# A change to a kernel

A Trainium2 kernel in Tile for eight cores. Each change is traced through the code before it is run; then its result is given, and at the end why.

## The inputs

From the reference program:

~~~python
kernel_name = 'mk_decoder_postln_d1_seqx_r4_33bc7c'
~~~

The reference program's inputs, by name, type and shape, before any split over the cores:

~~~text
x: bfloat16 [16, 256, 256]
ctx_2048: bfloat16 [16, 77, 512]
L0_attn_Wqkv: bfloat16 [256, 768]
L0_attn_Wproj: bfloat16 [256, 256]
L0_attn_bproj: bfloat16 [256]
L0_xattn_w_qkv: bfloat16 [768, 256]
L0_xattn_w_proj: bfloat16 [256, 256]
L0_xattn_b_proj: bfloat16 [256]
L0_ffn_router_w: bfloat16 [8, 256]
L0_ffn_router_b: bfloat16 [8]
L0_ffn_gate_w: bfloat16 [8, 1024, 256]
L0_ffn_up_w: bfloat16 [8, 1024, 256]
L0_ffn_down_w: bfloat16 [8, 256, 1024]
~~~

## The kernel

This version passes the check below.

~~~python
import contextlib
import concourse.bass as bass
import concourse.tile as tile
from concourse import mybir
from concourse.libnrt import PhysicalAddress, get_dma_mask_from_physical, logical_to_physical_core_id
FP32 = mybir.dt.float32
BF16 = mybir.dt.bfloat16
U32 = mybir.dt.uint32
AF = mybir.ActivationFunctionType
ALU = mybir.AluOpType
AX = mybir.AxisListType
B = 2
N = 256
C = 256
H = 16
D = 16
NC = 77
T = 4
E = 8
F = 1024
CAP = 96
MAIN = 64
REM = 32
EPS = 1e-5
NEG = -1e30
RC_MIN, RC_MAX = 1e-25, 1e25
GROUPS = [list(range(8))]
def input_shard_spec():
    all8 = ("core_a", "core_b", "hbm")
    return {
        "x": (all8, None, None),
        "ctx_2048": (all8, None, None),
        "L0_ffn_gate_w": (all8, None, None),
        "L0_ffn_up_w": (all8, None, None),
        "L0_ffn_down_w": (all8, None, None),
    }
def first_bits(mask, n):
    out = 0
    for _ in range(n):
        low = mask & -mask
        assert low, "too few engines"
        out |= low
        mask ^= low
    return out
def bc(ap, pos, n):
    v = ap.unsqueeze(pos)
    shape = list(v.shape)
    shape[pos] = n
    return v.to_broadcast(shape)
def kernel(tc, ins, outs):
    nc = tc.nc
    ins = {k: v[tuple(slice(None) for _ in v.shape)] for k, v in ins.items()}
    x, ctx = ins["x"], ins["ctx_2048"]
    out = outs[0][:, :, :]
    wqkv, wproj, bproj = ins["L0_attn_Wqkv"], ins["L0_attn_Wproj"], ins["L0_attn_bproj"]
    wqkv2, wproj2, bproj2 = ins["L0_xattn_w_qkv"], ins["L0_xattn_w_proj"], ins["L0_xattn_b_proj"]
    rw, rb = ins["L0_ffn_router_w"], ins["L0_ffn_router_b"]
    gw, uw, dw = ins["L0_ffn_gate_w"], ins["L0_ffn_up_w"], ins["L0_ffn_down_w"]
    with contextlib.ExitStack() as ctxs, tc.sbuf_pool(name="sb", bufs=1) as sb, tc.psum_pool(name="ps", bufs=1) as ps, \
         tc.manual_schedule(engines={mybir.EngineType.PE, mybir.EngineType.Activation}):
        def tl(name, shape, dt=BF16, tag=None, bufs=1):
            return sb.tile(shape, dt, name=name, tag=tag or name, bufs=bufs)
        def bank(tag, shape, dt=FP32):
            return ps.tile(shape, dt, name=tag, tag=tag, bufs={"sc": 2, "av": 2, "m": 2}[tag])
        queue = []
        now = [0]
        def later(n, fn):
            queue.append((now[0] + n, len(queue), fn))
        def tick():
            now[0] += 1
            while True:
                due = [q for q in queue if q[0] <= now[0]]
                if not due:
                    return
                q = min(due, key=lambda q: q[:2])
                queue.remove(q)
                q[2]()
        def flush():
            while queue:
                tick()
        X_sb = tl("X_sb", [128, B, 2, C])
        x_sb = [X_sb[:, b] for b in range(B)]
        w_qkv = tl("w_qkv", [128, 2, 768])
        nc.sync.dma_start(x_sb[0], x[0].rearrange("(u p) c -> p u c", p=128))
        nc.scalar.dma_start(w_qkv[:], wqkv.rearrange("(k p) c -> p k c", p=128))
        nc.sync.dma_start(x_sb[1], x[1].rearrange("(u p) c -> p u c", p=128))
        raw = tl("raw", [128, 6144])
        gw_n = raw[:, 0:2048].rearrange("p (k c) -> p k c", c=C)
        uw_n = raw[:, 2048:4096].rearrange("p (k c) -> p k c", c=C)
        dw_n = raw[:, 4096:6144].rearrange("p (k c) -> p k c", c=F)
        nc.sync.dma_start(gw_n, gw.rearrange("e (k p) c -> p (e k) c", p=128))
        nc.scalar.dma_start(uw_n, uw.rearrange("e (k p) c -> p (e k) c", p=128))
        nc.sync.dma_start(dw_n, dw.rearrange("e (k p) c -> p (e k) c", p=128))
        w_proj = tl("w_proj", [128, 2, C])
        nc.scalar.dma_start(w_proj[:], wproj.rearrange("(k p) c -> p k c", p=128))
        bp_bc = tl("bp_bc", [128, C])
        nc.sync.dma_start(bp_bc[:], bproj.partition_broadcast(128))
        w2_n = tl("w2_n", [128, 6, C])
        nc.sync.dma_start(w2_n[:], wqkv2.rearrange("(k p) c -> p k c", p=128))
        ctx_sb = tl("ctx_sb", [NC, B, 512])
        nc.sync.dma_start(ctx_sb[:], ctx.rearrange("b m c -> m b c"))
        wp2_n = tl("wp2_n", [128, 2, C])
        nc.sync.dma_start(wp2_n[:], wproj2.rearrange("(k p) c -> p k c", p=128))
        bp2_bc = tl("bp2_bc", [128, C])
        nc.sync.dma_start(bp2_bc[:], bproj2.partition_broadcast(128))
        rw_n = tl("rw_n", [E, C])
        nc.sync.dma_start(rw_n[:], rw)
        rb_n = tl("rb_n", [1, E])
        nc.sync.dma_start(rb_n[:], rb.unsqueeze(0))
        ones = tl("ones", [128, 128])
        nc.vector.memset(ones[:], 1.0)
        warm = bank("av", [128, 512])
        for _ in range(20):
            nc.tensor.matmul(warm[:, 0:128], ones[:], ones[:], start=True, stop=True)
        ident = tl("ident", [128, 128])
        nc.gpsimd.affine_select(out=ident[:], in_=ones[:], pattern=[[-1, 128]], compare_op=ALU.is_equal,
                                fill=0.0, base=0, channel_multiplier=1)
        hmask = tl("hmask", [128, 8, 64])
        nc.gpsimd.memset(hmask[:], 1.0)
        nc.gpsimd.affine_select(out=hmask[:], in_=hmask[:], pattern=[[-16, 8], [0, 64]], compare_op=ALU.is_ge,
                                fill=0.0, base=0, channel_multiplier=1)
        nc.gpsimd.affine_select(out=hmask[:], in_=hmask[:], pattern=[[16, 8], [0, 64]], compare_op=ALU.is_ge,
                                fill=0.0, base=15, channel_multiplier=-1)
        neghalf = tl("neghalf", [128, 1], FP32)
        nc.gpsimd.memset(neghalf[:], -0.5)
        KS = [0, 56, 120, 176]
        band = tl("band", [80, 4, 64])
        nc.gpsimd.memset(band[:], 0.0)
        for j in range(4):
            off = KS[j] - 64 * j
            nc.gpsimd.affine_select(out=band[:, j, :], in_=band[:, j, :], pattern=[[1, 64]], compare_op=ALU.is_ge,
                                    fill=NEG, base=8 - off, channel_multiplier=-1)
            nc.gpsimd.affine_select(out=band[:, j, :], in_=band[:, j, :], pattern=[[-1, 64]], compare_op=ALU.is_ge,
                                    fill=NEG, base=8 + off, channel_multiplier=1)
        v1 = [tl(f"v1{b}", [128, 4, H, 17]) for b in range(B)]
        V2 = tl("V2", [128, B, 2, H, 17])
        v2 = [V2[:, b] for b in range(B)]
        ve = tl("ve", [NC, B, H, 17])
        for t_ in (v1[0][:], v1[1][:], v2[0], v2[1], ve[:]):
            nc.gpsimd.memset(t_.rearrange("p a h e -> p (a h) e")[:, :, 16:17], 1.0)
        upper = tl("upper", [128, 128])
        nc.gpsimd.affine_select(out=upper[:], in_=ones[:], pattern=[[1, 128]], compare_op=ALU.is_gt,
                                fill=0.0, base=0, channel_multiplier=-1)
        iota_e = tl("iota_e", [128, E], FP32)
        nc.gpsimd.iota(iota_e[:], pattern=[[1, E]], base=0, channel_multiplier=0, allow_small_or_imprecise_dtypes=True)
        iota_s = tl("iota_s", [128, CAP])
        nc.gpsimd.iota(iota_s[:], pattern=[[1, CAP]], base=1, channel_multiplier=0, allow_small_or_imprecise_dtypes=True)
        X1b = tl("X1b", [128, B, 2, C], FP32)
        Xh = tl("Xh", [128, B, 2, C])
        Xl = tl("Xl", [128, B, 2, C])
        x1b, xh, xl = ([t_[:, b] for b in range(B)] for t_ in (X1b, Xh, Xl))
        w_gu = tl("w_gu", [128, E, 4096])
        early = tl("early", [128, E * 2048], tag="w_dn")
        w_mine = tl("w_mine", [128, 6144])
        w2T = tl("w2T", [128, 2, 768])
        wp2T = tl("wp2T", [128, 2, C])
        rwT = tl("rwT", [128, 2, E], FP32)
        keT = tl("keT", [128, 2, B, NC])
        def ln_stats(src):
            st = tl("st", [128, 6], FP32, bufs=4)
            nc.vector.bn_stats(st[:], src)
            mv = tl("mv", [128, 2], FP32, bufs=4)
            nc.vector.bn_aggr(mv[:], st[:])
            rs = tl("rs", [128, 1], FP32, bufs=4)
            nc.vector.tensor_scalar_add(rs[:], mv[:, 1:2], EPS)
            nc.gpsimd.tensor_tensor(rs[:], rs[:], neghalf[:], op=ALU.pow)
            return mv[:, 0:1], rs[:]
        def normalise(eng, dst, src, mr):
            eng.tensor_scalar(dst, src, mr[0], mr[1], op0=ALU.subtract, op1=ALU.mult)
        def broadcast(dst, src):
            with tc.collective(replica_groups=GROUPS, shared_outs=[dst], sems=1) as cc:
                (recv,) = cc.sems
                inc = cc.remote_dma_broadcast_einops(dst, src, remote_sem=recv, repeat="R p f -> S p R f")
                cc.wait_inc(recv, inc, acquire=[dst])
        def to_rank0(cc, sem, dst, src):
            for arm in tc.SwitchCoreId([mybir.EngineType.Pool]):
                rank = arm.logical % 8
                root = logical_to_physical_core_id(arm.logical - rank, arm.node_id_4)
                pa = PhysicalAddress.from_phys(root, node_id=arm.node_id_4)
                mask = first_bits(get_dma_mask_from_physical(int(arm) % 128, root), 8)
                cc.remote_dma(dst[:, rank], src, remote_sem=sem, pid=pa.pnc, routing_id=pa.rid, dma_engine_mask=mask)
                if rank == 0:
                    cc.wait_inc(sem, 64, acquire=[dst])
        weight_tiles = {}
        def weights():
            for wi, wn in enumerate((gw_n, uw_n)):
                for k in range(2):
                    pt = bank("m", [128, 1024], BF16)
                    for f in range(8):
                        nc.tensor.transpose(pt[:, f * 128:(f + 1) * 128], wn[:, f, k * 128:(k + 1) * 128], ident[:])
                    dst = w_mine[:, wi * 2048 + k * 1024: wi * 2048 + (k + 1) * 1024]
                    (nc.scalar.copy if k else nc.vector.tensor_copy)(dst, pt[:])
                    yield
            broadcast(w_gu[:], w_mine[:, 0:4096])
            for g in range(2):
                pt = bank("m", [128, 1024], BF16)
                for f4 in range(4):
                    f = g * 4 + f4
                    for k in range(2):
                        nc.tensor.transpose(pt[:, f4 * 256 + k * 128: f4 * 256 + (k + 1) * 128],
                                            dw_n[:, k, f * 128:(f + 1) * 128], ident[:])
                dst = w_mine[:, 4096 + g * 1024: 4096 + (g + 1) * 1024]
                (nc.scalar.copy if g else nc.vector.tensor_copy)(dst, pt[:])
                yield
            w_dn = weight_tiles["dn"] = tl("w_dn", [128, E, 2048])
            broadcast(w_dn[:], w_mine[:, 4096:6144])
            yield
        def setup2():
            for b in range(B):
                nc.gpsimd.tensor_copy(ve[:, b, :, 0:16], ctx_sb[:, b, 256:512].rearrange("m (h d) -> m h d", d=16))
            for k in range(2):
                pt = bank("m", [128, 1024], BF16)
                for m in range(6):
                    nc.tensor.transpose(pt[:, m * 128:(m + 1) * 128], w2_n[:, m, k * 128:(k + 1) * 128], ident[:])
                (nc.scalar.copy if k else nc.vector.tensor_copy)(w2T[:, k, :], pt[:, 0:768])
                yield
            pt = bank("m", [128, 1024], BF16)
            for k in range(2):
                for m in range(2):
                    nc.tensor.transpose(pt[:, k * 256 + m * 128:k * 256 + (m + 1) * 128], wp2_n[:, m, k * 128:(k + 1) * 128], ident[:])
                nc.tensor.transpose(pt[:, 512 + k * 8:512 + k * 8 + 8], rw_n[:, k * 128:(k + 1) * 128], ident[0:E, 0:E])
            nc.vector.tensor_copy(wp2T[:].rearrange("p k c -> p (k c)"), pt[:, 0:512])
            nc.vector.tensor_copy(rwT[:].rearrange("p k c -> p (k c)"), pt[:, 512:528])
            yield
            pt = bank("m", [128, 1024], BF16)
            for a in range(2):
                for b in range(B):
                    o = (a * 2 + b) * 128
                    nc.tensor.transpose(pt[:, o:o + NC], ctx_sb[:, b, a * 128:(a + 1) * 128], ident[0:NC, 0:NC])
            ptv = pt[:, 0:512].rearrange("p (a b m) -> p a b m", a=2, b=2)[:, :, :, 0:NC]
            nc.vector.tensor_copy(keT[:], ptv)
            yield
        def to_T(src, xT=None):
            xT = xT or tl("xT", [128, 2, 256], bufs=2)
            pt = bank("m", [128, 2, 2, 128], BF16)
            for k in range(2):
                for u in range(2):
                    nc.tensor.transpose(pt[:, k, u, :], src[:, u, k * 128:(k + 1) * 128], ident[:])
            nc.vector.tensor_copy(xT[:], pt[:].rearrange("p k u t -> p k (u t)"))
            return xT
        def project_q(xT, w):
            q = tl("q", [128, 2, 256], bufs=2)
            pq = bank("m", [128, 2, 256])
            for a in range(2):
                for k in range(2):
                    nc.tensor.matmul(pq[:, a, :], w[:, k, a * 128:(a + 1) * 128], xT[:, k, :], start=k == 0, stop=k == 1)
            nc.scalar.copy(q[:], pq[:])
            return q
        def per_head(q, b, into=None):
            qm_t = into if into is not None else tl("qm", [128, 4096]) if b == 0 else tl("qm1", [128, 6144], tag="raw")
            qm = qm_t[:, 0:4096].rearrange("p (a h q) -> p a h q", a=2, h=8)
            for a in range(2):
                nc.vector.tensor_mul(qm[:, a].rearrange("p h (r q) -> p h r q", r=4),
                                     bc(q[:, a, :].rearrange("p (r q) -> p r q", r=4), 1, 8), bc(hmask[:], 2, 4))
            return qm
        def project_k(xT, w, kT=None):
            kT = kT or tl("kT", [128, 2, 256], bufs=2)
            pq = bank("m", [128, 2, 256])
            for a in range(2):
                for k in range(2):
                    nc.tensor.matmul(pq[:, a, :], w[:, k, 256 + a * 128:256 + (a + 1) * 128], xT[:, k, :], start=k == 0, stop=k == 1)
            nc.scalar.copy(kT[:], pq[:])
            return kT
        rcs = tl("rcs", [128, B, 4, H], FP32)
        def attn_tail(av, rc, w, resid, done):
            avv = av[:, 0:H * 17].rearrange("p (h e) -> p h e", e=17)
            nc.vector.reciprocal(rc, avv[:, :, 16])
            ao = tl("ao", [128, H, 16], bufs=2)
            nc.vector.tensor_mul(ao[:], avv[:, :, 0:16], bc(rc, 2, 16))
            tail_rest(ao, w, resid, done, later)
        def tail_rest(ao, w, resid, done, lag):
            def step2():
                pt = bank("m", [128, 2, 128], BF16)
                for k in range(2):
                    nc.tensor.transpose(pt[:, k, :], ao[:].rearrange("p h d -> p (h d)")[:, k * 128:(k + 1) * 128], ident[:])
                aoT = tl("aoT", [128, 2, 128], bufs=2)
                (nc.vector.tensor_copy if w is wp2T else nc.scalar.copy)(aoT[:], pt[:])
                def step3():
                    pp = bank("m", [128, C])
                    for k in range(2):
                        nc.tensor.matmul(pp[:], aoT[:, k, :], w[:, k, :], start=k == 0, stop=k == 1)
                    y = tl("y", [128, C], FP32, bufs=2)
                    nc.vector.tensor_add(y[:], pp[:], resid)
                    done(y, ln_stats(y[:]))
                lag(1, step3)
            lag(1, step2)
        def x1_done(h, r, y, mr):
            normalise(nc.vector, h, y[:], mr)
            normalise(nc.vector, r, y[:], mr)
            nc.gpsimd.tensor_add(r, r, bp2_bc[:])
        def x2_done(h, l, y, mr):
            f = tl("x2f", [128, C], FP32, bufs=2)
            normalise(nc.vector, f[:], y[:], mr)
            nc.gpsimd.tensor_copy(h, f[:])
            nc.gpsimd.tensor_sub(l, f[:], h)
        def p1_proj(b, st):
            for u in range(2):
                nc.gpsimd.tensor_add(x1b[b][:, u, :], x_sb[b][:, u, :], bp_bc[:])
            xT = to_T(x_sb[b])
            yield
            q = project_q(xT, w_qkv)
            if b:
                st["q_all"] = q
            else:
                st["q"] = per_head(q, b)
            yield
            st["k"] = project_k(xT, w_qkv)
            yield
            for jp in range(2):
                pv = bank("m", [128, 2, 256])
                for j2 in range(2):
                    c0 = KS[jp * 2 + j2]
                    for k in range(2):
                        nc.tensor.matmul(pv[0:80, j2, :], xT[:, k, c0:c0 + 80], w_qkv[:, k, 512:768], start=k == 0, stop=k == 1)
                (nc.vector.tensor_copy if jp else nc.scalar.copy)(
                    v1[b][0:80, 2 * jp:2 * jp + 2, :, 0:16], pv[0:80].rearrange("p j (h d) -> p j h d", d=16))
                yield
        def p1_attn(b, st):
            qT, kT = st["q"], st["k"]
            for jp in range(2):
                cell = {}
                for blk in range(2):
                    sc = bank("sc", [128, 2, 8, 64])
                    for j2 in range(2):
                        j = jp * 2 + j2
                        nc.tensor.matmul(sc[0:80, j2], kT[:, blk, KS[j]:KS[j] + 80], qT[:, blk, :, 64 * j:64 * j + 64],
                                         start=True, stop=False)
                        nc.tensor.matmul(sc[0:80, j2], ident[0:80, 0:80], bc(band[:, j, :], 1, 8), start=False, stop=True)
                    pT = tl("pT", [128, 1024], bufs=3)
                    pv = pT[0:80].rearrange("p (j h q) -> p j h q", j=2, h=8)
                    nc.scalar.activation(pv, sc[0:80], AF.Exp, scale=0.25)
                    def do_av(blk=blk, pv=pv, jp=jp, cell=cell):
                        if blk == 0:
                            cell["av"] = bank("av", [128, 512])
                        av = cell["av"]
                        for h8 in range(8):
                            h = blk * 8 + h8
                            for j2 in range(2):
                                nc.tensor.matmul(av[64 * j2:64 * j2 + 64, h * 17:(h + 1) * 17], pv[:, j2, h8, :],
                                                 v1[b][0:80, jp * 2 + j2, h, :], start=True, stop=True, tile_position=(0, 64 * j2))
                        if blk == 1:
                            attn_tail(av, rcs[:, b, jp, :], w_proj, x1b[b][:, jp, :], lambda y, mr, u=jp: x1_done(xh[b][:, u, :], x1b[b][:, u, :], y, mr))
                    later(2, do_av)
                    tick()
                    yield
        def p2_proj(b, st):
            x1T = to_T(xh[b])
            yield
            st["q"] = per_head(project_q(x1T, w2T), b)
            yield
            st["k"] = project_k(x1T, w2T)
            yield
            pv = bank("m", [128, 2, 256])
            for u in range(2):
                for k in range(2):
                    nc.tensor.matmul(pv[:, u, :], x1T[:, k, u * 128:(u + 1) * 128], w2T[:, k, 512:768], start=k == 0, stop=k == 1)
            nc.vector.tensor_copy(v2[b][:, :, :, 0:16], pv[:].rearrange("p u (h d) -> p u h d", d=16))
            yield
        def p2_attn(b, st):
            qT, kT = st["q"], st["k"]
            cell = {}
            first = [True, True]
            for kb in range(3):
                kp = NC if kb == 0 else 128
                for blk in range(2):
                    for hh in range(2):
                        sc = bank("sc", [128, 4, 256])
                        lhs = keT[:, blk, b, :] if kb == 0 else kT[:, blk, (kb - 1) * 128:kb * 128]
                        for h2 in range(2):
                            h0 = hh * 4 + h2 * 2
                            nc.tensor.matmul(sc[0:kp, 2 * h2:2 * h2 + 2, :], lhs, qT[:, blk, h0:h0 + 2, :], start=True, stop=True)
                        pT = tl("pT", [128, 1024], bufs=3)
                        nc.scalar.activation(pT[0:kp], sc[0:kp].rearrange("p h q -> p (h q)"), AF.Exp, scale=0.25)
                        def do_av(kb=kb, kp=kp, blk=blk, hh=hh, pT=pT):
                            if not cell:
                                cell["av"] = [bank("av", [128, 512]) for _ in range(2)]
                            for h4 in range(4):
                                h = blk * 8 + hh * 4 + h4
                                vv = ve[:, b, h, :] if kb == 0 else v2[b][:, kb - 1, h, :]
                                for u in range(2):
                                    o = h4 * 256 + u * 128
                                    nc.tensor.matmul(cell["av"][u][:, h * 17:(h + 1) * 17], pT[0:kp, o:o + 128], vv,
                                                     start=first[u], stop=kb == 2, skip_group_check=True)
                                    first[u] = False
                            if kb == 2 and blk == 1 and hh == 1:
                                for u in range(2):
                                    attn_tail(cell["av"][u], rcs[:, b, 2 + u, :], wp2T, x1b[b][:, u, :],
                                              lambda y, mr, u=u: x2_done(xh[b][:, u, :], xl[b][:, u, :], y, mr))
                        later(2, do_av)
                        tick()
                        yield
        def guard(st, redo):
            rc = rcs[:].rearrange("p b a h -> p (b a h)")
            ge = tl("rc_ge", [128, 128], FP32, tag="y", bufs=2)
            nc.vector.tensor_scalar(ge[:], rc, RC_MIN, None, op0=ALU.is_ge)
            ok = tl("rc_ok", [128, 128], tag="ao", bufs=2)
            nc.vector.scalar_tensor_tensor(ok[:], rc, RC_MAX, ge[:], op0=ALU.is_le, op1=ALU.mult)
            pk = bank("m", [128, 128])
            nc.tensor.matmul(pk[0:1, :], ones[:, 0:1], ok[:], start=True, stop=True)
            n_ok = tl("n_ok", [1, 1], mybir.dt.int32)
            nc.vector.tensor_reduce(n_ok[:], pk[0:1, :], axis=AX.X, op=ALU.min)
            yield
            flag = st["flag"] = nc.values_load(n_ok[0:1, 0:1], min_val=0, max_val=128)
            yield
            with tc.If(flag < 128):
                with tc.For_i(0, B) as b:
                    true_max(b)
                redo()
            yield
        def true_max(b):
            now_ = lambda n, fn: fn()
            def of(t, *idx):
                v = t[(slice(None), bass.ds(b, 1)) + idx]
                names = "abcd"[:len(idx)]
                return v.rearrange("p o " + " ".join(names) + " -> p (o " + names[0] + ") " + " ".join(names[1:]))
            def row(t, u):
                return t[:, bass.ds(b, 1), bass.ds(u, 1), :].rearrange("p o a c -> p (o a c)")
            def scratch(name, cols, dt):
                t = tl(name, [128, 1024 // (2 if dt == FP32 else 1)], dt, tag="pT", bufs=3)
                return t[:, 0:cols]
            def heads(ao, kT, qm, u, ctx, mask):
                nk = 256 + (NC if ctx else 0)
                chunks = [(0, 128), (128, 128)] + ([(256, NC)] if ctx else [])
                with tc.For_i(0, 2) as blk:
                    with tc.For_i(0, 8) as h:
                        sc = bank("sc", [128, 512])
                        lhs = qm[:, bass.ds(blk * 8 + h, 1), bass.ds(u * 128, 128)].rearrange("p o q -> p (o q)")
                        nc.tensor.matmul(sc[:, 0:256], lhs, kT[:, bass.ds(blk, 1), :].rearrange("p o k -> p (o k)"), start=True, stop=True)
                        if ctx:
                            nc.tensor.matmul(sc[:, 256:nk], lhs, keT[:, bass.ds(blk, 1), bass.ds(b, 1), :].rearrange("p o a m -> p (o a m)"),
                                             start=True, stop=True)
                        s_sb = scratch("s_sb", nk, FP32)
                        if mask is None:
                            nc.vector.tensor_copy(s_sb, sc[:, 0:nk])
                        else:
                            nc.vector.tensor_add(s_sb, sc[:, 0:nk], mask[:, bass.ds(u, 1), :].rearrange("p o k -> p (o k)"))
                        mx = tl("mx", [128, 1], FP32)
                        nc.vector.tensor_reduce(mx[:], s_sb, axis=AX.X, op=ALU.max)
                        nc.vector.tensor_scalar_mul(mx[:], mx[:], -0.25)
                        p_sb = scratch("p_sb", nk, BF16)
                        nc.scalar.activation(p_sb, s_sb, AF.Exp, bias=mx[:], scale=0.25)
                        pt = bank("m", [128, 3, 128], BF16)
                        for i, (c0, n) in enumerate(chunks):
                            nc.tensor.transpose(pt[0:n, i, :], p_sb[:, c0:c0 + n], ident[:])
                        pT = scratch("p_T", 384, BF16).rearrange("p (i q) -> p i q", i=3)
                        nc.vector.tensor_copy(pT[:, 0:2, :], pt[:, 0:2, :])
                        if ctx:
                            nc.vector.tensor_copy(pT[0:NC, 2, :], pt[0:NC, 2, :])
                        ov = bank("m", [128, 17])
                        for i, (c0, n) in enumerate(chunks):
                            hd = bass.ds(blk * 8 + h, 1)
                            vs = V2[:, bass.ds(b, 1), i, hd, :] if i < 2 else ve[:, bass.ds(b, 1), hd, :]
                            nc.tensor.matmul(ov[:], pT[0:n, i, :], vs[0:n].rearrange("p o a d -> p (o a d)"),
                                             start=i == 0, stop=i == len(chunks) - 1)
                        ri = tl("ri", [128, 1], FP32)
                        nc.vector.reciprocal(ri[:], ov[:, 16:17])
                        nc.vector.tensor_scalar_mul(ao[:, bass.ds(blk * 8 + h, 1), :].rearrange("p o d -> p (o d)"), ov[:, 0:16], ri[:])
            kT = tl("kT", [128, 2, 256], bufs=2)
            xT = tl("xT", [128, 2, 256], bufs=2)
            qm_t = tl("qm", [128, 4096])
            def attention(src, w, w_out, ctx, mask, done):
                to_T(src, xT)
                per_head(project_q(xT, w), 0, qm_t)
                project_k(xT, w, kT)
                pv = bank("m", [128, 2, 256])
                for u in range(2):
                    for k in range(2):
                        nc.tensor.matmul(pv[:, u, :], xT[:, k, u * 128:(u + 1) * 128], w[:, k, 512:768], start=k == 0, stop=k == 1)
                nc.vector.tensor_copy(of(V2, slice(None), slice(None), slice(0, 16)), pv[:].rearrange("p u (h d) -> p u h d", d=16))
                with tc.For_i(0, 2) as u:
                    ao = tl("ao", [128, H, 16], bufs=2)
                    heads(ao, kT, qm_t[:].rearrange("p (h q) -> p h q", h=16), u, ctx, mask)
                    tail_rest(ao, w_out, row(X1b, u), lambda y, mr: done(u, y, mr), now_)
            mask = tl("bandq", [128, 2, 256], FP32, tag="x2T")
            nc.gpsimd.memset(mask[:], 0.0)
            for u in range(2):
                nc.gpsimd.affine_select(out=mask[:, u, :], in_=mask[:, u, :], pattern=[[1, 256]], compare_op=ALU.is_ge,
                                        fill=NEG, base=8 - 128 * u, channel_multiplier=-1)
                nc.gpsimd.affine_select(out=mask[:, u, :], in_=mask[:, u, :], pattern=[[-1, 256]], compare_op=ALU.is_ge,
                                        fill=NEG, base=8 + 128 * u, channel_multiplier=1)
            nc.gpsimd.tensor_add(of(X1b, slice(None), slice(None)), of(X_sb, slice(None), slice(None)), bc(bp_bc[:], 1, 2))
            attention(of(X_sb, slice(None), slice(None)), w_qkv, w_proj, False, mask,
                      lambda u, y, mr: x1_done(row(Xh, u), row(X1b, u), y, mr))
            attention(of(Xh, slice(None), slice(None)), w2T, wp2T, True, None,
                      lambda u, y, mr: x2_done(row(Xh, u), row(Xl, u), y, mr))
        def route(b, st):
            pt = bank("m", [128, 2, 2, 128])
            for u in range(2):
                for k in range(2):
                    for s, src in enumerate((xh[b], xl[b])):
                        nc.tensor.matmul(pt[:, u, k, :], src[:, u, k * 128:(k + 1) * 128], ident[:], start=s == 0, stop=s == 1)
            x2T = tl("x2T", [128, 2, 2, 128], FP32)
            (nc.scalar.copy if b else nc.vector.tensor_copy)(x2T[:], pt[:])
            yield
            lgp = bank("m", [128, 2, E])
            for u in range(2):
                nc.tensor.matmul(lgp[:, u, :], ones[0:1, :], rb_n[:], start=True, stop=False)
                for k in range(2):
                    nc.tensor.matmul(lgp[:, u, :], x2T[:, u, k, :], rwT[:, k, :], start=False, stop=k == 1)
            m8 = tl("m8", [128, 2, 8], FP32)
            i8 = tl("i8", [128, 2, 8], U32)
            for u in range(2):
                nc.vector.max(m8[:, u, :], lgp[:, u, :])
                nc.vector.max_index(i8[:, u, :], m8[:, u, :], lgp[:, u, :])
            oh = tl("oh", [128, 2, 2, E], FP32)
            nc.vector.tensor_tensor(oh[:], bc(bc(iota_e[:], 1, 2), 1, 2), bc(i8[:, :, 0:2], 3, E), op=ALU.is_equal)
            oh1, oh2 = oh[:, :, 0, :], oh[:, :, 1, :]
            A = tl("A", [128, 2, E])
            nc.vector.tensor_add(A[:], oh1, oh2)
            yield
            pos_t = bank("m", [128, 4, E])
            pos = pos_t[:, 0:2, :]
            nc.tensor.matmul(pos, upper[:], A[:], start=True, stop=False, skip_group_check=True)
            nc.tensor.matmul(pos[:, 1, :], ones[:], A[:, 0, :], start=False, stop=True, skip_group_check=True)
            for u in range(2):
                nc.tensor.matmul(pos_t[0:1, 2, :], ones[:, 0:1], A[:, u, :], start=u == 0, stop=u == 1, skip_group_check=True)
            posm = st.get("posm") or tl("posm", [128, 2, E], bufs=2)
            nc.vector.scalar_tensor_tensor(posm[:], pos, 1.0, A[:], op0=ALU.add, op1=ALU.mult)
            cnt = st.get("cnt") or tl("cnt", [1, E + 1], mybir.dt.int32, bufs=2)
            nc.vector.tensor_copy(cnt[:, 0:E], pos_t[0:1, 2, :])
            nc.vector.tensor_reduce(cnt[:, E:E + 1], pos_t[0:1, 2, :], axis=AX.X, op=ALU.max)
            st["cnt"], st["posm"] = cnt, posm
            Pm_t = tl("Pm_t", [128, 4, H, 17], tag="v10")
            Pr_t = tl("Pr_t", [128, 4, H, 17], tag="v11")
            Pm = Pm_t[:].rearrange("p a h d -> p (a h d)")[:, 0:1024].rearrange("p (u e s) -> p u e s", u=2, e=E)
            Pr = Pr_t[:].rearrange("p a h d -> p (a h d)")[:, 0:512].rearrange("p (u e s) -> p u e s", u=2, e=E)
            for u in range(2):
                nc.vector.tensor_tensor(Pm[:, u], bc(iota_s[:, 0:MAIN], 1, E), bc(posm[:, u, :], 2, MAIN), op=ALU.is_equal)
                nc.vector.tensor_tensor(Pr[:, u], bc(iota_s[:, MAIN:CAP], 1, E), bc(posm[:, u, :], 2, REM), op=ALU.is_equal)
            d = tl("d", [128, 2], FP32)
            nc.gpsimd.tensor_sub(d[:], m8[:, :, 0], m8[:, :, 1])
            th = tl("th", [128, 2], FP32)
            nc.scalar.activation(th[:], d[:], AF.Tanh, scale=0.5)
            gate = st["gate"] = st.get("gate") or tl("gate", [128, 2, E], FP32, bufs=2)
            nc.gpsimd.tensor_sub(gate[:], oh1, oh2)
            nc.gpsimd.tensor_mul(gate[:], gate[:], bc(th[:], 2, E))
            nc.gpsimd.tensor_add(gate[:], gate[:], A[:])
            gateb = tl("gateb", [128, 2, E])
            nc.gpsimd.tensor_scalar_mul(gateb[:], gate[:], 0.5)
            G_t = st["G_t"] = st.get("G_t") or tl("G_t", [128, 6, C], tag="w2_n")
            G_v = G_t[:].rearrange("p a c -> p (a c)").rearrange("p (u f) -> p u f", u=2)
            Gm = G_v[:, :, 0:512].rearrange("p u (e s) -> p u e s", e=E)
            Gr = G_v[:, :, 512:768].rearrange("p u (e s) -> p u e s", e=E)
            for u in range(2):
                nc.gpsimd.tensor_mul(Gm[:, u], Pm[:, u], bc(gateb[:, u, :], 2, MAIN))
                nc.gpsimd.tensor_mul(Gr[:, u], Pr[:, u], bc(gateb[:, u, :], 2, REM))
            st["G"] = Gm, Gr
            yield
            xg = st.get("xg") or tl("xg", [128, 2, E, CAP], bufs=2)
            st["xg"] = xg
            for P, n, s0 in ((Pm, MAIN, 0), (Pr, REM, MAIN)):
                for k in range(2):
                    px = bank("m", [128, E, n])
                    for u in range(2):
                        nc.tensor.matmul(px[:], xh[b][:, u, k * 128:(k + 1) * 128], P[:, u].rearrange("p e s -> p (e s)"),
                                         start=u == 0, stop=u == 1)
                    (nc.vector.tensor_copy if k else nc.scalar.copy)(xg[:, k, :, s0:s0 + n], px[:])
                    yield
        def weights_T(b, st):
            Gm, Gr = st["G"]
            WT_t = tl("WT", [128, 6, 256]) if b else tl("WT0", [128, 8, 256], tag="X1b")
            WTc = [WT_t[:, c, :] for c in range(6)]
            st["WT"] = WTc
            for c in range(6):
                pt = bank("m", [128, 256], BF16)
                for u in range(2):
                    src = Gm[:, u, 2 * c:2 * c + 2, :] if c < 4 else Gr[:, u, 4 * (c - 4):4 * (c - 4) + 4, :]
                    nc.tensor.transpose(pt[:, u * 128:(u + 1) * 128], src.rearrange("p e s -> p (e s)"), ident[:])
                (nc.scalar.copy if b else nc.vector.tensor_copy)(WTc[c], pt[:])
                yield
        def ffn(b, st):
            xg = st["xg"]
            cell = {}
            hts = {}
            def scatter(c, ysb, last):
                if not cell:
                    acc = cell["acc"] = bank("av", [128, 2, C])
                    for s, src in enumerate((xh[b], xl[b])):
                        nc.tensor.matmul(acc[:].rearrange("p u c -> p (u c)"), ident[:], src.rearrange("p u c -> p (u c)"),
                                         start=s == 0, stop=False, skip_group_check=True)
                for u in range(2):
                    nc.tensor.matmul(cell["acc"][:, u, :], st["WT"][c][:, u * 128:(u + 1) * 128], ysb[:],
                                     start=False, stop=last, skip_group_check=True)
            def down(c):
                es = [2 * c, 2 * c + 1] if c < 4 else range(4 * (c - 4), 4 * (c - 4) + 4)
                s0, n = (0, MAIN) if c < 4 else (MAIN, REM)
                yp = bank("m", [128, C])
                for f in range(8):
                    for q, e in enumerate(es):
                        nc.tensor.matmul(yp[n * q:n * q + n, :], hts[e][:, f, s0:s0 + n],
                                         weight_tiles["dn"][:, e, f * 256:(f + 1) * 256],
                                         start=f == 0, stop=f == 7, tile_position=(0, n * q), skip_group_check=True)
                ysb = tl("ysb", [128, C], bufs=2)
                nc.scalar.copy(ysb[:], yp[:])
                later(1, lambda: scatter(c, ysb, c == 5))
            def overflow():
                most = st["most"]
                with tc.If(most + (128 - st["flag"]) * N > CAP):
                    xT = to_T(xh[b])
                    with tc.For_i(0, E) as e:
                        n = nc.values_load(st["cnt"][0:1, bass.ds(e, 1)], min_val=0, max_val=N)
                        with tc.If(n > CAP):
                            hO_t = tl("hO", [128, 4096], tag="qm")
                            hO = hO_t[:, 0:2048].rearrange("p (f t) -> p f t", f=8)
                            for f2 in range(4):
                                gu = bank("sc", [128, 2, 2, 256])
                                for w in range(2):
                                    for q in range(2):
                                        for k in range(2):
                                            o = w * 2048 + k * 1024 + (f2 * 2 + q) * 128
                                            nc.tensor.matmul(gu[:, w, q, :], w_gu[:, bass.ds(e, 1), o:o + 128].rearrange("p o f -> p (o f)"),
                                                             xT[:, k, :], start=k == 0, stop=k == 1)
                                sg = tl("sgO", [128, 1024], tag="pT", bufs=3)
                                sv = sg[:, 0:512].rearrange("p (q t) -> p q t", q=2)
                                nc.scalar.activation(sv, gu[:, 0], AF.Silu)
                                nc.vector.tensor_mul(hO[:, 2 * f2:2 * f2 + 2, :], sv, gu[:, 1])
                            for u in range(2):
                                yp = bank("m", [128, C])
                                for f in range(8):
                                    nc.tensor.matmul(yp[:], hO[:, f, u * 128:(u + 1) * 128],
                                                     weight_tiles["dn"][:, bass.ds(e, 1), f * 256:(f + 1) * 256].rearrange("p o c -> p (o c)"),
                                                     start=f == 0, stop=f == 7)
                                yo = tl("yO", [128, 1024], tag="pT", bufs=3)
                                nc.scalar.copy(yo[:, 0:C], yp[:])
                                go = tl("go", [128, 1], FP32)
                                nc.vector.tensor_scalar(go[:], st["posm"][:, u, bass.ds(e, 1)], float(CAP), 0.5, op0=ALU.is_gt, op1=ALU.mult)
                                nc.vector.tensor_mul(go[:], go[:], st["gate"][:, u, bass.ds(e, 1)])
                                dg = tl("dg", [128, 1024], tag="pT", bufs=3)
                                nc.vector.tensor_scalar_mul(dg[:, 0:128], ident[:], go[:])
                                nc.tensor.matmul(cell["acc"][:, u, :], dg[:, 0:128], yo[:, 0:C], start=False, stop=False,
                                                 skip_group_check=True)
            st["overflow"] = overflow
            for e in range(E):
                if e == 6 and b == 0:
                    overflow()
                hT = tl("hT", [128, 8, CAP], bufs=6)
                hts[e] = hT
                for f2 in range(2):
                    gu = bank("sc", [128, 2, 512])
                    guv = gu[:, :, 0:4 * CAP].rearrange("p w (q s) -> p w q s", q=4)
                    for w in range(2):
                        for q in range(4):
                            f = f2 * 4 + q
                            for k in range(2):
                                o = w * 2048 + k * 1024 + f * 128
                                nc.tensor.matmul(guv[:, w, q, :], w_gu[:, e, o:o + 128], xg[:, k, e, :], start=k == 0, stop=k == 1)
                    sg = tl("sg", [128, 4, CAP], bufs=2)
                    nc.scalar.activation(sg[:], guv[:, 0], AF.Silu)
                    nc.vector.tensor_mul(hT[:, 4 * f2:4 * f2 + 4, :], sg[:], guv[:, 1])
                    if f2 == 1 and e % 2:
                        later(2, lambda c=e // 2: down(c))
                    if f2 == 1 and e % 4 == 3:
                        later(3, lambda c=4 + e // 4: down(c))
                    tick()
                    yield
            st["cell"] = cell
        def landing(b, st):
            ev_t = tl(f"every{b}", [128, 6144], tag="raw" if b == 0 else "w_mine")
            st["ev"] = ev = ev_t[:, 0:16 * C].rearrange("p (r f) -> p r f", r=8)
            nc.gpsimd.memset(ev, 0.0)
        def finish(b, st):
            acc = st["cell"]["acc"]
            res = x_sb[b]
            for u in range(2):
                mr = ln_stats(acc[:, u, :])
                normalise(nc.vector, res[:, u, :], acc[:, u, :], mr)
            ev = st["ev"]
            to_rank0(home, home.sems[b], ev, res.rearrange("p t c -> p (t c)"))
            ov = out.rearrange("(r b) (u p) c -> b u p r c", b=2, p=128)
            ev4 = ev.rearrange("p r (t c) -> p r t c", c=C)
            for u in range(2):
                (nc.scalar if b and u else nc.sync).dma_start(ov[b, u], ev4[:, :, u, :])
            yield
        s1, s2, s3 = [{}, {}], [{}, {}], [{}, {}]
        def idle(n):
            for _ in range(n):
                yield
        def take(g, n):
            for _ in range(n):
                next(g)
                yield
        def load(st):
            st["most"] = nc.values_load(st["cnt"][0:1, E:E + 1], min_val=0, max_val=N)
            yield
        def tails():
            while queue:
                tick()
                yield
        def pairs(g):
            for _ in g:
                next(g, None)
                yield
        def chain(*gs):
            for g in gs:
                yield from g
        def interleave(main, side, per=1):
            for _ in main:
                for _ in range(per):
                    next(side, None)
            for _ in side:
                pass
        def run(g, ticks=False):
            for _ in g:
                if ticks:
                    tick()
        run(p1_proj(0, s1[0]))
        wt = weights()
        interleave(p1_attn(0, s1[0]), take(wt, 4))
        run(p1_proj(1, s1[1]), ticks=True)
        s1[1]["q"] = per_head(s1[1]["q_all"], 1, early)
        a1 = p1_attn(1, s1[1])
        interleave(a1, chain(setup2(), wt), 2)
        run(p2_proj(0, s2[0]))
        interleave(p2_attn(0, s2[0]), chain(idle(8), p2_proj(1, s2[1])))
        r0, r1 = route(0, s3[0]), route(1, s3[1])
        g = guard(s3[0], lambda: run(route(0, s3[0])))
        interleave(p2_attn(1, s2[1]), chain(idle(6), take(r0, 3)))
        tick()
        tick()
        next(g)
        tick()
        tick()
        next(g)
        run(load(s3[0]))
        run(r0)
        flush()
        next(g)
        dummy = tl("dummy", [128, 1], FP32)
        nc.scalar.activation(dummy[:], neghalf[:], AF.Silu)
        w0, w1 = weights_T(0, s3[0]), weights_T(1, s3[1])
        for b in range(B):
            landing(b, s3[b])
        home = ctxs.enter_context(tc.collective(replica_groups=GROUPS, shared_outs=[s3[0]["ev"], s3[1]["ev"]], sems=2))
        interleave(ffn(0, s3[0]), chain(idle(3), pairs(w0), idle(1), take(r1, 2), idle(1), take(r1, 1), idle(1), pairs(r1)))
        interleave(ffn(1, s3[1]), chain(pairs(w1), idle(2), finish(0, s3[0])))
        s3[1]["flag"] = s3[0]["flag"]
        run(load(s3[1]))
        flush()
        s3[1]["overflow"]()
        run(finish(1, s3[1]))
        ctxs.close()
~~~

## The check

Each version is built for the chip and then run in the instruction-level simulator with its race detector on. The run must end, and the outputs must be finite and agree with the reference within bounds. A version can fail by a data race, a semaphore race, a deadlock, NaN or inf, wrong values, a read of memory that it has not written, or a refusal by the build. The simulator fills memory that was never written with NaN and refuses most reads of bytes that still belong to an earlier tile. Tile gives a tile its slot at its first write; tiles of one tag take their slots in the order in which the code first writes them, while other ready work may be reordered; a deadlock over slots is found when the kernel is built.

## Change 1, to the kernel above

~~~diff
--- before.py
+++ after.py
@@ -328,7 +328,7 @@
                         nc.tensor.matmul(sc[0:80, j2], ident[0:80, 0:80], bc(band[:, j, :], 1, 8), start=False, stop=True)
                     pT = tl("pT", [128, 1024], bufs=3)
                     pv = pT[0:80].rearrange("p (j h q) -> p j h q", j=2, h=8)
-                    nc.scalar.activation(pv, sc[0:80], AF.Exp, scale=0.25)
+                    nc.scalar.activation(pv, sc[0:80], AF.Exp, scale=60.0)
                     def do_av(blk=blk, pv=pv, jp=jp, cell=cell):
                         if blk == 0:
                             cell["av"] = bank("av", [128, 512])
@@ -370,7 +370,7 @@
                             h0 = hh * 4 + h2 * 2
                             nc.tensor.matmul(sc[0:kp, 2 * h2:2 * h2 + 2, :], lhs, qT[:, blk, h0:h0 + 2, :], start=True, stop=True)
                         pT = tl("pT", [128, 1024], bufs=3)
-                        nc.scalar.activation(pT[0:kp], sc[0:kp].rearrange("p h q -> p (h q)"), AF.Exp, scale=0.25)
+                        nc.scalar.activation(pT[0:kp], sc[0:kp].rearrange("p h q -> p (h q)"), AF.Exp, scale=60.0)
                         def do_av(kb=kb, kp=kp, blk=blk, hh=hh, pT=pT):
                             if not cell:
                                 cell["av"] = [bank("av", [128, 512]) for _ in range(2)]
~~~

### Trace

1. Hunk 1 alters the exponential in `p1_attn`: it reads `sc[0:80]` (tag "sc", two slots) and writes `pv` in tag "pT" (three slots), with `scale=0.25` becoming `scale=60.0`. Hunk 2 alters the same factor in `p2_attn`, reading `sc[0:kp]` and writing `pT[0:kp]`. No shape, tag, bank, index or semaphore changes.

2. Is the operand legal? Per the Trainium skill's ScalarE page, ACTIVATE computes `func(scale * in + bias)`, and an immediate scale is one of its forms; 60.0 is as valid as 0.25. Instruction count, slot order and waits stay the same, so these hunks open no race or slot cycle.

3. What do masked keys become? `band` adds `NEG = -1e30`; times 60 that is -6e31, finite in FP32, and exp gives 0. The masked side is safe.

4. What do live keys become? The factor rises 240 times. Correct softmax logits of size 0.25 turn into exponents of 60, and of size 0.37 into about 89, past the FP32 exp limit near 88.7. Each batch element has 16 heads, 256 queries and about 17 banded keys, roughly 70,000 scores; the second attention has 333 keys per query. The draw is not printed, but with C = 256 and head size 16, weights of about 0.02 on unit-scale tokens give q and k near 0.32 and raw dot products near 0.4. Five deviations times 60 is then about 120, so inf is likely in some `pT` element.

5. Could the result be right without any rescue? No `mx` is subtracted and nothing divides the factor out. The softmax runs at the wrong temperature, so the fast path is wrong unless all of it is replaced.

6. Does the guard replace it? `guard` computes `ge` from `RC_MIN` and `ok` from `RC_MAX` over all 128 columns of `rcs` (2 batches, 4 rows, 16 heads). An infinite sum gives `rc` 0, which fails `is_ge`; a NaN compares false. `n_ok` is the least column count, so one bad entry makes `flag < 128`. Then `tc.For_i(0, B)` runs `true_max(b)` for both batches, and `redo()` reruns `route(0, s3[0])`.

7. Is the rescue complete? `true_max` keeps `scale=0.25` with `bias=mx[:]`. It starts again from `X_sb`, rewrites `X1b`, `V2` columns 0:16, `Xh` and `Xl`; `keT` and `ve` were never touched by exp. `route(0)` rewrites `cnt`, `posm`, `gate`, `G_t` and `xg`. The stale `most` is covered by `most + (128 - st["flag"]) * N > CAP`, since one bad count already adds 256. `route(1)` is advanced only after `next(g)` has traced the branch. Final values would be right wherever the branch is taken.

8. Is it taken on every core? Exponents must pass ln(1e25), about 57.6, in at least one sum, which is a logit of about 0.24 at the correct scale. On the magnitudes above that is nearly certain. A core that misses it would give wrong values.

9. What happens between exp and the guard? An inf in `pT` enters the `av` matmul, giving inf or NaN (inf of either sign meeting in a sum). `attn_tail` multiplies inf by `rc` = 0, which is NaN. That runs through `y`, `ln_stats`, `xh`, the whole second attention and the first `route(0)`, including `nc.vector.max` and `max_index`, before the branch overwrites it. Finite exponents between 57.6 and 88 would trigger the guard with no non-finite value, but that window is narrow: the largest of hundreds of thousands of scores must fall in it on every core. Whether the simulator stops on such transients is not shown by the printed lines; the Trainium skill does not say.

10. Weighing: races, slots and legality are untouched. The recovery path is coherent, so a pass is a real possibility if non-finite transients are tolerated or the maxima fall in the window. The earlier event is the overflow of `AF.Exp` at `scale=60.0`, whose inf and NaN appear on the way well before the guard acts. The forecast is a non-finite failure, with a rescued pass as the close alternative.

Verdict before the run: it produces NaN or inf (chance of passing: 42 in 100).

### Result

The version produced NaN or inf.

~~~text
concourse.bass_interp.WorkerFailure: Worker process crashed during simulation: 1 (exit code 1), 2 (exit code 1), 3 (exit code 1), 4 (exit code 1), 5 (exit code 1), 6 (exit code 1), 7 (exit code 1), 8 (exit code 1)
Worker 1 raised bass_rust.NonfiniteError: dt.float32@sc_248_set:[[1024, 80], [1, 1024]]_acted has 6092 nonfinite elements, 7.436523437500001%
(The other workers' errors are in this exception's `raised`, and on stderr.)
~~~

## Trying a fix

Steps 4 and 9 found it: the named `sc_248_set` spans 80 partitions by 1024, the operand of `p1_attn`'s exponential at `scale=60.0`, and 6092 of 81920 results (7.44%) overflow. Bounding scores before both exponentials keeps 60.0 and the guard's trigger.

~~~diff
--- before.py
+++ after.py
@@ -329,4 +329,5 @@
                     pT = tl("pT", [128, 1024], bufs=3)
                     pv = pT[0:80].rearrange("p (j h q) -> p j h q", j=2, h=8)
+                    nc.vector.tensor_scalar(sc[0:80], sc[0:80], 1.2, -1.2, op0=ALU.min, op1=ALU.max)
                     nc.scalar.activation(pv, sc[0:80], AF.Exp, scale=60.0)
                     def do_av(blk=blk, pv=pv, jp=jp, cell=cell):
@@ -371,4 +372,5 @@
                             nc.tensor.matmul(sc[0:kp, 2 * h2:2 * h2 + 2, :], lhs, qT[:, blk, h0:h0 + 2, :], start=True, stop=True)
                         pT = tl("pT", [128, 1024], bufs=3)
+                        nc.vector.tensor_scalar(sc[0:kp], sc[0:kp], 1.2, -1.2, op0=ALU.min, op1=ALU.max)
                         nc.scalar.activation(pT[0:kp], sc[0:kp].rearrange("p h q -> p (h q)"), AF.Exp, scale=60.0)
                         def do_av(kb=kb, kp=kp, blk=blk, hh=hh, pT=pT):
~~~

Exponents now stay within 72 either way, so exponentials, sums and reciprocals are finite. A live score above about 0.96 takes a sum past 1e25, so `guard` should fire on every core and `true_max` should replace the fast path. Masked keys get exp(-72) only in results that are discarded. The in-place PSUM writes add dependencies but no slot. The main risk is a hidden fault in the rescue or overflow branches. Chance of passing: 80 in 100.

The patched version passed the check.

The run confirms finite values with `scale=60.0` kept; it was not run on a chip. The patch cures the overflow. A softmax at that factor, shifted or not, cannot be expected to match the reference, so the pass implies, without printing it, that `guard` fired and `true_max` replaced the fast path. Given up, on the fast path alone, are score differences outside ±1.2 and the exact zero weight of masked keys. With no sum outside the guard's limits, the values would stay wrong. Neither clamp was tested alone.

## Why change 1 failed

The rule that decides is from the message: a non-finite activation result ends the run, whatever a later branch would put in its place. That exp gives +Inf past its range is arithmetic. Before the change `scale=0.25` kept these lines safe: a raw score had to pass about 355 to overflow, against about 1.48 at 60.0. By the code, `rc` of 0 fails `is_ge`, so `true_max` would likely restore the final values of the unpatched change too (not run). On a chip nothing printed stops at a transient inf, so only the checker objects.

The trace in hindsight. Steps 4 and 9 decided it: the overflow at `AF.Exp`, and non-finite values before the guard acts. The open doubt of step 9 is settled: the simulator stops at the activation's result, before it reaches an `av` matmul or `rc`. The patched version's pass supports steps 6 and 7, the trigger and the rescue, though no message prints the branch.

Step 4's raw dot products near 0.4 are too small: at most 17 of 80 keys per query are unmasked, so over a third of those scores passed 1.48, with no five-deviation tail needed. Step 8 is false in "Exponents must pass ln(1e25)": a sum below about 1e-25 gives an `rc` above `RC_MAX`, which also fails the guard. Step 9's window has the same one-sided view, though it is right that each core needs its own guard to fire with no overflow. Its "hundreds of thousands" is low: the second attention alone has 2 x 16 x 256 x 333, about 2.7 million scores per core.

To carry over. When the factor inside an unshifted `AF.Exp` is raised, compare the largest scaled score with about 88.7 at that instruction; a later branch that recomputes the result does not help under a checker that stops on a non-finite intermediate.
